# A change to a kernel

A Trainium2 kernel in raw Bass. Each change is traced through the code before it is run; then its result is given, and at the end why.

## The inputs

From the reference program:

~~~python
kernel_name = 'mk_audio_tower_d1_tok_audfeat256_r4_4c1b69'
~~~

The reference program's inputs, by name, type and shape:

~~~text
x: float32 [8, 4, 375]
L0_tok_W1: float32 [64, 4]
L0_tok_b1: float32 [64]
L0_tok_W2: float32 [64, 64]
L0_tok_b2: float32 [64]
L0_tok_W3: float32 [64, 4]
L0_tok_b3: float32 [64]
L0_tok_W4: float32 [64, 64]
L0_tok_b4: float32 [64]
L0_attn_edge_index: int32 [2, 16384]
L0_attn_edge_attr: float32 [16384, 3]
L0_attn_Wq: float32 [64, 64]
L0_attn_bq: float32 [64]
L0_attn_Wk: float32 [64, 64]
L0_attn_bk: float32 [64]
L0_attn_Wv: float32 [64, 64]
L0_attn_bv: float32 [64]
L0_attn_Wo: float32 [64, 64]
L0_attn_bo: float32 [64]
L0_attn_We: float32 [3, 8]
L0_attn_be: float32 [8]
L0_ffn_W_gat: float32 [64, 16]
L0_ffn_att_src: float32 [4, 4]
L0_ffn_att_dst: float32 [4, 4]
L0_ffn_b_gat: float32 [16]
L0_ffn_ln_gamma: float32 [16]
L0_ffn_ln_beta: float32 [16]
L0_ffn_W1: float32 [4, 64, 128]
L0_ffn_b1: float32 [4, 128]
L0_ffn_W2: float32 [4, 128, 64]
L0_ffn_b2: float32 [4, 64]
L0_ffn_edge_index: int32 [2, 262144]
~~~

## The kernel

This version passes the check below. Parts that the changes do not touch are left out, as marked.

~~~python
from contextlib import ExitStack
from itertools import chain
import numpy as np
import concourse.bass as bass
from concourse import mybir
F32 = mybir.dt.float32
F16 = mybir.dt.float16
BF16 = mybir.dt.bfloat16
I32 = mybir.dt.int32
ALU = mybir.AluOpType
ACT = mybir.ActivationFunctionType
AX = mybir.AxisListType.X
MAX_ALL = bass.bass_isa.ReduceOp.max
B, DIN, L, D = 8, 4, 375, 64
STEPS = 8
H, HD = 8, 8
M = B * L
P = 125
KT = L // P
NT = M // P
GH, EX = 4, 4
GF = GH * EX
# ... lines 23 to 31 left out
CAP = 104
OWN_PARTS, OWN_KEEP = 8, 24
RANKS = 8
# ... lines 35 to 42 stand in the diff
GROUP = 64
PART, KEEP = 128, 24
# ... lines 45 to 49 left out
NPART = JG // PART
WIDE, MORE = 1024, 16
NWIDE = JG // WIDE
KEPT = NPART * KEEP + NWIDE * MORE
HOTS = KEPT // 16
LO, HI = 64, 47
HALF_IOTA = 192
FINDS = (L + 7) // 8
RES = 2 * GH + GF
# ... lines 59 to 61 left out
MAX_ROW = BIAS_ROW + 3
MAX_PARTS = 2
ONES_ROW = 3 * H
def constants():
# ... lines 66 to 75 left out
        for part in range(3):
# ... lines 77 to 83 left out
    scale = np.ones((128, 1), np.float32)
# ... lines 85 to 94 left out
def graph_transformer_block(nc, x, w_step, w_in, w_mix, w_c,
# ... lines 96 to 100 left out
    with ctx:
        def sb(name, shape, dt=F32):
            return ctx.enter_context(nc.sbuf_tensor(name, shape, dt))
        def sem(name):
# ... lines 105 to 112 stand in the diff
        wstep = sb("wstep", [128, 128])
        win = sb("win", [128, 128])
# ... lines 115 to 118 left out
        eps = sb("eps", [128, 1])
# ... lines 120 to 124 left out
        vecs = sb("vecs", [128, 5, GF])
# ... lines 126 to 135 left out
        part = sb("part", [128, 1])
# ... lines 137 to 141 left out
        def view(first, at, shape, dt=F32):
# ... lines 143 to 152 left out
        stat = sb("stat", [128, 4, NT])
# ... lines 154 to 171 left out
        on = view(5, 9 * L, [KT, D])
# ... lines 173 to 185 left out
        bias = sb("bias", [128, KT, H])
# ... lines 187 to 204 left out
        src_idx = sb("src_idx", [128, CAP], I32)
# ... lines 206 to 213 left out
        packed_i, below_i, real_src = (search_words[:, k * REALS:(k + 1) * REALS].bitcast(I32) for k in range(3))
        real_tmp, real_tile, real_own = (hot_words[:, 2 * k * REALS:2 * (k + 1) * REALS].bitcast(F32) for k in range(3))
# ... lines 216 to 228 stand in the diff
        flags = sb("flags", [128, 6])
        clamped = sb("clamped", [128, NT])
        clampT = sb("clampT", [128, 128])
        counts = sb("counts", [HI, LO])
        node_counts = sb("node_counts", [NT, P])
        got = state[:, :, :].rearrange("p a b -> p (a b)")[:, 0:CAP * (GF + GH)].rearrange(
            "p (c f) -> p c f", f=GF + GH)
# ... lines 236 to 244 left out
        gprod = sb("gprod", [128, NT, GF])
        sums = sb("sums", [128, NT])
        lastrow = sb("lastrow", [128, GF + GH])
        ends = sb("ends", [128, NT, RES])
# ... lines 249 to 251 left out
        s1, s2, s3, s4 = (sb(f"s{k}", [128, NT, GH]) for k in range(1, 5))
# ... lines 253 to 263 left out
        wts = sb("wts", [128, 3, NT, GH])
        gnum = sb("gnum", [128, NT, GF])
        gsq = sb("gsq", [128, NT, GF])
        own_row = sb("own_row", [128, 1])
        gate = sb("gate", [128, NT, EX])
        other_num = sb("other_num", [128, NT, GF])
        other_den = sb("other_den", [128, NT, GH])
        beta = sb("beta", [128, EX])
        wins = sb("wins", [128, NT, EX])
        pairs_won = sb("pairs_won", [128, 3, NT, EX])
        hid = tok_x[:, 0:EX, :]
        pairs = view(0, 0, [B // 2, L])
        yexp = view(0, 0, [NT, EX, D])
        wide = view(3, 0, [CAP * NT])
        res = view(5, 0, [CAP, RES])
# ... lines 279 to 296 left out
        hist_done = sem("hist_done")
        counts_sunk = sem("counts_sunk")
        counts_folded = sem("counts_folded")
        counts_ready = sem("counts_ready")
# ... lines 301 to 321 left out
        var_ready = sem("var_ready")
        std_ready = sem("std_ready")
# ... lines 324 to 364 left out
        y_copied = sem("y_copied")
        exp_in = sem("exp_in")
        exp_out = sem("exp_out")
        res_ready = sem("res_ready")
# ... lines 369 to 374 stand in the diff
        flags_ready = sem("flags_ready")
# ... lines 376 to 387 left out
        g_res_out = sem("g_res_out")
# ... lines 389 to 397 stand in the diff
        block = ctx.enter_context(nc.Block())
        class Own:
            def __init__(self, eng, own):
                self.eng, self.own, self.n = eng, own, 0
            def did(self, ins):
                ins.then_inc(self.own, 1)
                self.n += 1
            def settle(self):
                self.eng.wait_ge(self.own, self.n)
# ... lines 407 to 409 left out
        def if_lists_overflowed(eng, body, at_end=None):
            eng.wait_ge(over_ready, 1)
            over = eng.value_load(over_i[0:1, 0:1], min_val=0, max_val=1)
            with eng.If(over > 0):
                with eng.Fori(0, E_GAT // GROUP) as i:
                    body(i)
                if at_end:
# ... lines 417 to 427 stand in the diff
        N_WEIGHTS = 10
# ... lines 429 to 439 left out
        def order(ahead, behind=1):
# ... lines 441 to 460 left out
        def bc(ap, axis, shape):
            return ap.unsqueeze(axis).to_broadcast(shape)
# ... lines 463 to 478 left out
        def _(sp):
            sp.dma_start(tgt_i[:, :], att_tgt).then_inc(tgt_in, 16)
            for k in range(2):
                sp.dma_start(search[:, k, JA:], c_iota[:, k * HALF_IOTA:(k + 1) * HALF_IOTA]).then_inc(tgt_in, 16)
            sp.dma_start(iota[:, :], c_iota).then_inc(tgt_in, 16)
            sp.dma_start(part[:, :], c_part).then_inc(tgt_in, 16)
            sp.dma_start(dst_i, gat_dst).then_inc(edges_in, 16)
            sp.dma_start(src_i, gat_src).then_inc(edges_in, 16)
            sp.wait_ge(zeros_set, 1)
            sp.dma_start(exchange.rearrange("(p s) a -> p (s a)", p=P), own_tab[0:P, :]).then_inc(exchange_zeroed, 16)
            for a, b_ in ((sel[:, :, :, :, :], c_sel), (ext[:, :, :], c_ext), (q_ones[:, :], c_q_ones),
                          (eyeb[:, :], c_eyeb), (qk_scale[:, :], c_scale)):
                sp.dma_start(a, b_).then_inc(consts_in, 16)
            for a, b_ in ((wqk[:, :], w_qk), (wv[:, :], w_v), (wo[:, :], w_o), (wgat[:, :], w_gat),
# ... lines 493 to 496 left out
                sp.dma_start(a, b_).then_inc(weights_in, 16)
            with sp.Fori(0, B // 2) as i:
                for par in range(2):
                    for g, done in enumerate((max0_in, max1_in)):
                        sp.wait_ge(maxT_ready, 4 * i + 2 * par + g + 1)
                        for r in range(2):
                            for w in range(2):
                                to, at = 64 * w + MAX_ROW, (2 * w + r) * MAX_PARTS
                                sp.dma_start(qst[to:to + MAX_PARTS, par, 2 * g + r, :], maxT[at:at + MAX_PARTS, g, :]).then_inc(done, 16)
            sp.wait_ge(tab_ready, 1)
# ... lines 507 to 529 stand in the diff
                    flat = a.rearrange("(o p) j -> o (p j)", o=1)
                    sp.dma_start(raw_i[:, k, :], flat[:, bass.ds(i * GROUP, GROUP)].to_broadcast([128, GROUP])).then_inc(g_raw_in, 16)
# ... lines 532 to 539 stand in the diff
        @block.gpsimd
        def _(pool):
# ... lines 542 to 559 left out
            pool.tensor_scalar(f_count, src_i, float(LAST), NOT_COUNTED, ALU.is_lt, ALU.mult).then_inc(counts_keyed, 1)
# ... lines 561 to 575 left out
            def gather_rows(first, end, done):
                for c in range(first, end):
                    pool.indirect_dma_start(
                        out=got[:, c, :], out_offset=None, in_=node_rows,
                        in_offset=bass.IndirectOffsetOnAxis(ap=src_idx[:, c:c + 1], axis=0)).then_inc(done, 16)
            def gather_ends(first, end, done, table=edge_rows, idx=end_idx):
                for t in range(first, end):
                    pool.indirect_dma_start(
                        out=ends[:, t, :], out_offset=None, in_=table,
                        in_offset=bass.IndirectOffsetOnAxis(ap=idx[:, t:t + 1], axis=0)).then_inc(done, 16)
            pool.wait_ge(lists_ready, 1)
            pool.wait_ge(tab_out, 16)
            gather_rows(0, NEAR - 4, gathered)
# ... lines 589 to 592 left out
                    in_offset=bass.IndirectOffsetOnAxis(ap=pack_idx[:, k:k + 1], axis=0)).then_inc(packed_in, 16)
            gather_rows(NEAR - 4, NEAR, gathered)
# ... lines 595 to 605 stand in the diff
                pool.sem_clear(done)
                pool.sem_inc(tell, 1)
            def group_rows(i):
# ... lines 609 to 611 left out
                take(pool, g_res_out, 16)
# ... lines 613 to 623 stand in the diff
                rows = slice(32 * (b // 2), 32 * (b // 2) + n)
# ... lines 625 to 630 left out
            def quarter(b, r, way):
                at = 64 * (way ^ turned(b, r - 1))
# ... lines 633 to 663 left out
            def mix_up(b, stop):
                at = 64 * turned(b, STEPS - 1)
                return pe.matmul(mixed(b), wmix[at:at + 64, :], state[at:at + 64, b, 0:L], start=False, stop=stop)
            def mix_down(b, stop):
                at = 64 - 64 * turned(b, STEPS - 1)
# ... lines 669 to 700 left out
            def pass_through(kind, par, half, i, b, made):
# ... lines 702 to 733 left out
                elif kind in ("pv0", "pv1"):
                    first = H // 2 if kind == "pv0" else 0
# ... lines 736 to 892 left out
        def _(act):
# ... lines 894 to 932 left out
            def passed(kind, par, half, i, b):
# ... lines 934 to 945 left out
                elif kind in ("q0", "q1", "q2", "q3"):
                    act.wait_ge(misc_full, 2 * half + (i + 1))
                    act.activation(qst[:, par, int(kind[1]), :], ps[:, bank, 0:L], ACT.Identity,
                                   bias=q_ones[:, 0:1]).then_inc(free, 1)
# ... lines 950 to 983 left out
            def row_stats(b, piece):
                for k in range(KT):
# ... lines 986 to 990 left out
                    else:
                        act.activation(scrap, row, ACT.Square, bias=stat[0:P, 0, t], accum_out=sums[0:P, t]).then_inc(stats_ready, 1)
# ... lines 993 to 1012 left out
            act.sem_inc(exp_done, 2)
# ... lines 1014 to 1022 left out
            def exponentials(n, out_, in_):
                act.wait_ge(exp_in, n)
                act.activation(out_, in_, ACT.Exp).then_inc(exp_out, 1)
# ... lines 1026 to 1033 left out
            def group_exponentials(i):
# ... lines 1035 to 1037 left out
                act.activation(wts[0:P, 0:2, :, :], wts[0:P, 0:2, :, :], ACT.Exp).then_inc(g_exp_out, 1)
            def other_weights():
                act.activation(wts[0:P, 1:3, :, :], wts[0:P, 1:3, :, :], ACT.Exp).then_inc(g_exp_out, 1)
            def other_weights_again():
                take(act, g_exp_in, 1)
# ... lines 1043 to 1055 stand in the diff
            did, settle = own.did, own.settle
            did(v.memset(state[:, :, 0:1], 0.0))
            v.memset(state[:, :, L + 1:L + 2], 0.0).then_inc(state_zeroed, 1)
            did(v.memset(eps[:, :], EPS))
            did(v.memset(flags[:, :], 0.0))
# ... lines 1061 to 1067 stand in the diff
                did(v.tensor_copy(search[:, k, 0:JA], tgt_i[:, :]))
            did(v.tensor_scalar(own_row[:, :], part[:, :], float(JA) / RANKS, float(JA), ALU.mult, ALU.add))
            did(v.tensor_scalar(lane_no[:, :], part[:, :], 1.0 / RANKS, None, ALU.mult))
            for k in range(PACKS):
                did(v.tensor_scalar(place_no[:, k:k + 1], part[:, :], 1.0 / RANKS, 128.0 * k - NOWHERE, ALU.mult, ALU.add))
# ... lines 1073 to 1101 left out
            def real_edges():
# ... lines 1103 to 1114 left out
                v.sem_inc(keys_done, 1)
# ... lines 1116 to 1187 left out
            def count_steps():
# ... lines 1189 to 1204 left out
                for r in range(MORE // 8):
                    at = NPART * KEEP + 8 * NWIDE * r
# ... lines 1207 to 1230 left out
            list_work = chain(lane_steps(), count_steps())
# ... lines 1232 to 1314 left out
            def owner_steps():
                v.wait_ge(table_in, 16)
                for r in range(OWN_KEEP // 8):
                    yield from eighths_round(r)
                lowest = own_some.rearrange("p (q k) -> p q k", q=OWN_PARTS)[:, :, OWN_KEEP - 1]
                did(v.tensor_reduce(flags[0:P, 1:2], lowest, AX, ALU.max))
                settle()
                for c in range(0, CAP, 8):
                    owner_round(c)
                    yield
                did(v.tensor_copy(flags[0:P, 2:3], own_list[0:P, CAP - 1:CAP]))
                settle()
                did(v.tensor_reduce(flags[:, 3:4], flags[:, 0:3], AX, ALU.max))
                settle()
                for k in (4, 5):
                    did(v.tensor_tensor(flags[:, 3:4], flags[:, 3:4], flags[:, k:k + 1], ALU.max))
                    settle()
                yield
# ... lines 1333 to 1347 stand in the diff
                v.sem_inc(ends_known, 1)
            def lanes_of_places():
                v.wait_ge(starts_done, 1)
                start, end = over_cols[0:P, 1:2], over_cols[0:P, 2:3]
                did(v.tensor_copy(start, ps[0:P, 4, 0:1]))
                did(v.tensor_tensor(end, ps[0:P, 4, 0:1], over_cols[0:P, 0:1], ALU.add))
                did(v.tensor_scalar(picks[0:P, EXTRA + 1:EXTRA + 2], ps[0:P, 4, 0:1], -NOWHERE, None, ALU.add))
# ... lines 1355 to 1364 left out
                v.sem_inc(flags_ready, 1)
# ... lines 1366 to 1385 left out
            def spread_in():
                v.wait_ge(spread_done, 1)
                half = EXTRA // 2
                for j in range(2):
                    did(v.tensor_copy(got[0:P, SPLIT + j * half:SPLIT + (j + 1) * half, :],
# ... lines 1391 to 1397 stand in the diff
                v.wait_ge(cut, 2 * b + 1)
                v.tensor_copy(parts[:, 1, :], rest[:, :]).then_inc(cut, 1)
                v.wait_ge(cut, 2 * b + 2)
                v.tensor_tensor(parts[:, 2, :], rest[:, :], parts[:, 1, :], ALU.subtract).then_inc(parts_ready, 1)
            def cut_maxima(g, b):
                v.wait_ge(max_done, b * (KT * H) + KT * (4 * g + 4))
                high, low = (nparts[0:P, g, :, :, :, c] for c in range(MAX_PARTS))
                top = negmax[0:P, :, 4 * g:4 * g + 4].rearrange("p k (r w) -> p k w r", w=2)
                v.tensor_copy(high, top).then_inc(ncut, 1)
                v.wait_ge(ncut, 2 * b + g + 1)
                v.tensor_tensor(low, top, high, ALU.subtract).then_inc(negmax_ready, 1)
            def passed(kind, par, half, i, b):
# ... lines 1410 to 1412 left out
                elif kind in ("norm0", "norm1"):
# ... lines 1414 to 1416 left out
                    v.reciprocal(rden[0:P, :, :], turned[:, :, :, HD]).then_inc(rden_ready, 1)
# ... lines 1418 to 1421 left out
                elif kind == "out":
# ... lines 1423 to 1427 left out
                    v.sem_inc(free, 1)
            def maxima(n, head, bank):
                for t in range(KT):
                    v.wait_ge(score_full, n * KT + (t + 1))
                    v.tensor_reduce(negmax[0:P, t:t + 1, head], ps[0:P, bank + t, 0:L], AX, ALU.max, negate=True).then_inc(max_done, 1)
# ... lines 1433 to 1450 left out
            def variances(first, end):
                t = slice(first * KT, end * KT)
                v.wait_ge(stats_ready, 2 * KT * end)
                v.tensor_scalar(stat[0:P, 2, t], sums[0:P, t], 1.0 / D, EPS, ALU.mult, ALU.add).then_inc(var_ready, 1)
            def normalise_again(first, end, n):
                v.wait_ge(std_ready, n)
                did(v.reciprocal(stat[0:P, 1, first * KT:end * KT], stat[0:P, 3, first * KT:end * KT]))
                settle()
                for t in range(first * KT, end * KT):
                    ins = v.tensor_scalar(xn[0:P, t, :], h[0:P, t, :], stat[0:P, 0, t:t + 1], stat[0:P, 1, t:t + 1],
                                          ALU.add, ALU.mult)
                    if t % KT == KT - 1:
                        ins.then_inc(xn_ready, 1)
            def turn(b, par, half, i, ahead, behind=1):
                for kind, k, off in order(ahead, behind):
                    if kind == "step" and ahead:
                        maxima((b + 1) * H + k, k + 1 - 2 * (k % 2), 0)
                    elif kind in ("cut0", "cut1"):
# ... lines 1469 to 1475 stand in the diff
                        passed(kind, (par + off) % 2, half, i, b + off)
                        i = i + 1
                        if not ahead and (kind, off) == ("norm1", 0):
                            normalise_again(0, SOON, 1)
# ... lines 1480 to 1486 stand in the diff
            variances(SOON, B)
# ... lines 1488 to 1490 left out
            hg = ps[0:P, 7, 0:NT * GF].rearrange("p (t f) -> p t f", t=NT)
            r16 = [P, NT, GF]
            def by_head(ap):
                return ap.rearrange("p t (h e) -> p t h e", h=GH)
# ... lines 1495 to 1499 left out
            v.sem_inc(tab_ready, 1)
            v.tensor_tensor(gprod[0:P, :, :], hg, bc(vecs[0:P, 1, :], 1, r16), ALU.mult).then_inc(gat_read, 1)
# ... lines 1502 to 1516 left out
            def hot_group(i):
                if i > 1:
                    v.wait_ge(hist_done, i - 1)
                js = slice(16 * i, 16 * i + 16)
                v.tensor_tensor(hot_lo[:, i % 2, :, :], bc(lo_h[:, js], 2, [128, 16, LO]),
                                bc(iota_ps[:, 0:LO], 1, [128, 16, LO]), ALU.is_equal)
                v.tensor_tensor(hot_hi[:, i % 2, :, :], bc(hi_h[:, js], 2, [128, 16, HI]),
                                bc(iota_ps[:, 0:HI], 1, [128, 16, HI]), ALU.is_equal).then_inc(hot_ready, 1)
            def expert_output(n):
                b, e = divmod(n, EX)
                v.wait_ge(y_full, n + EX + 1)
# ... lines 1528 to 1540 stand in the diff
            def clamped_scores():
                v.wait_ge(lastrow_in, 16)
                did(v.tensor_tensor(e_self, tab[0:P, :, GF:GF + GH], adst[0:P, :, :], ALU.add))
                settle()
                did(v.scalar_tensor_tensor(out=e_self, in0=e_self, scalar=0.2, in1=e_self, op0=ALU.mult, op1=ALU.max))
                did(v.tensor_tensor(e_clamp, adst[0:P, :, :], bc(lastrow[0:P, GF:GF + GH], 1, r4), ALU.add))
# ... lines 1547 to 1609 left out
            def ask_exp(n):
                v.sem_inc(exp_in, 1)
                v.wait_ge(exp_out, n)
            def part_sums(k, done, n, c0, c1):
                v.wait_ge(done, n)
                for step, _ in enumerate(edge_sums(c0, c1, lambda: v.wait_ge(exp_out, k))):
                    if step == 0:
                        settle()
                        v.sem_inc(exp_in, 1)
                    yield
                v.sem_inc(res_ready, 1)
# ... lines 1621 to 1627 stand in the diff
            hot_group(0)
# ... lines 1629 to 1631 left out
            v.tensor_reduce(flag_row[0:1, 0:1], ps[0:1, 5, 0:128], AX, ALU.max).then_inc(over_own, 1)
# ... lines 1633 to 1635 left out
            v.sem_inc(y_copied, 2)
            for n in range(ROUNDS):
                expert_output(n)
                if n + 1 < HOTS:
# ... lines 1640 to 1642 left out
                if n == SPREAD:
# ... lines 1644 to 1664 stand in the diff
            did(v.tensor_copy(clamped[0:P, :], ps[0:P, 7, 320:320 + NT]))
# ... lines 1666 to 1668 left out
            did(v.tensor_reduce(beta[0:P, :], vecs[0:P, 4, :].rearrange("p (h e) -> p e h", h=GH), AX, ALU.add))
# ... lines 1670 to 1676 stand in the diff
                v.sem_inc(g_exp_in, 1)
                take(v, g_exp_out, 1)
            r4 = [P, NT, GH]
            def group_sums(i):
                v.sem_clear(vec)
                own.n = 0
                v.sem_inc(g_next, 1)
# ... lines 1684 to 1723 left out
                v.sem_inc(g_lists, 1)
# ... lines 1725 to 1728 left out
                v.sem_inc(g_res, 1)
# ... lines 1730 to 1744 left out
                for part_, k in ((acc, 0), (ends, 1)):
                    did(v.tensor_tensor(part_[0:P, :, GH:2 * GH], part_[0:P, :, GH:2 * GH], wts[0:P, k, :, :], ALU.mult))
                    did(v.tensor_tensor(by_head(part_[0:P, :, 2 * GH:RES]), by_head(part_[0:P, :, 2 * GH:RES]),
                                        bc(wts[0:P, k, :, :], 3, [P, NT, GH, EX]), ALU.mult))
                settle()
                did(v.tensor_tensor(acc[0:P, :, GH:RES], acc[0:P, :, GH:RES], ends[0:P, :, GH:RES], ALU.add))
                settle()
            counted = own.n
# ... lines 1753 to 1758 stand in the diff
                did(v.memset(acc[0:P, :, 0:GH], NEG))
# ... lines 1760 to 1764 left out
                did(v.tensor_copy(ends[0:P, :, :], acc[0:P, :, :]))
                did(v.memset(has_real[0:P, :], 1.0))
                settle()
                clamped_scores()
# ... lines 1769 to 1855 stand in the diff
            L0_attn_edge_index, L0_attn_edge_attr, L0_attn_Wq, L0_attn_bq, L0_attn_Wk, L0_attn_bk, L0_attn_Wv,
# ... lines 1857 to 1908 left out
~~~

## The check

Each version is built for the chip and then run in the instruction-level simulator with its race detector on. The run must end, and the outputs must be finite and agree with the reference within bounds. A version can fail by a data race, a semaphore race, a deadlock, NaN or inf, wrong values, a read of memory that it has not written, or a refusal by the build. The simulator fills memory that was never written with NaN and refuses most reads of bytes that still belong to an earlier tile. The race detector takes semaphore waits and drains, with what follows from them, as order. Queue order serves between TensorE's matmuls and transposes, except in the row-tile case below; on another engine it does not order a compute instruction's write after an earlier compute instruction's read, whatever the distance. It also counts as data races, when nothing orders them, two engines on one PSUM bank and 32-partition quadrant, reads included; two matmuls from different row tiles of one tiling mode into one bank and quadrant; and two Pool instructions in which different Q7 cores both read or both write the same 16 partitions, the cores being counted from each operand's start partition. A wait on an engine's compute instruction covers its earlier compute instructions. Most reads of SBUF or PSUM bytes last written under another tensor's name are refused, padding included.

## Change 1, to the kernel above

~~~diff
--- before.py
+++ after.py
@@ -35,8 +35,8 @@
 SLOTS = 128 * RANKS
 SRC_BITS, TILE_BITS = 12, 5
 SKIP = float(P * SLOTS + 72000)
-NEAR, SPLIT = 52, 76
-TOP, MID = 14, 8
+NEAR, SPLIT = 60, 76
+TOP, MID = 11, 7
 EXTRA = CAP - SPLIT
 PACKS = 2
 NOWHERE = 1000.0
@@ -105,8 +105,7 @@
             return ctx.enter_context(nc.semaphore(name))
         exchange = nc.dram_tensor("exchange", (P * SLOTS, 1), F32, kind="Internal").ap()
         node_rows = nc.dram_tensor("node_rows", (M, GF + GH), F32, kind="Internal").ap()
-        near_rows = nc.dram_tensor("near_rows", (P * NEAR, RES), F32, kind="Internal").ap()
-        middle_rows = nc.dram_tensor("middle_rows", (P * SPLIT, RES), F32, kind="Internal").ap()
+        part_rows = nc.dram_tensor("part_rows", (P * CAP, RES), F32, kind="Internal").ap()
         count_rows = nc.dram_tensor("count_rows", (HI * LO, 1), F32, kind="Internal").ap()
         edge_rows = nc.dram_tensor("edge_rows", (P * CAP, RES), F32, kind="Internal").ap()
         ps = ctx.enter_context(nc.psum_tensor("ps", [128, 8, 512], F32))
@@ -216,13 +215,12 @@
         low_i, code_i = (spare[:, k * KEPT:(k + 1) * KEPT].bitcast(I32) for k in (2, 3))
         node_i = search[:, :, :].rearrange("p a b -> p (a b)")[:, 0:KEPT].bitcast(I32)
         endf = sb("endf", [128, 2, NT])
-        near_idx = sb("near_idx", [128, NT], I32)
-        middle_idx = sb("middle_idx", [128, NT], I32)
+        part_idx = sb("part_idx", [128, NT], I32)
         pack_idx = sb("pack_idx", [128, PACKS], I32)
         lane_no = sb("lane_no", [128, 1])
         place_no = sb("place_no", [128, PACKS])
         place_col = sb("place_col", [128, PACKS])
-        over_cols = sb("over_cols", [128, 3])
+        over_cols = sb("over_cols", [128, 6])
         end_idx = sb("end_idx", [128, NT], I32)
         has_real = sb("has_real", [128, NT])
         ones_of = sb("ones_of", [128, NT])
@@ -369,6 +367,7 @@
         near_out = sem("near_out")
         middle_out = sem("middle_out")
         late_out = sem("late_out")
+        ends_late = sem("ends_late")
         ends_in = sem("ends_in")
         out_ready = sem("out_ready")
         out_done = sem("out_done")
@@ -389,9 +388,6 @@
         g_ends_in = sem("g_ends_in")
         ones_set = sem("ones_set")
         xT_ones_set = sem("xT_ones_set")
-        gates_ready = sem("gates_ready")
-        act_weighed = sem("act_weighed")
-        pool_weighed = sem("pool_weighed")
         cut = sem("cut")
         ncut = sem("ncut")
         rden_ready = sem("rden_ready")
@@ -417,11 +413,11 @@
                     at_end()
         SOON = B - 2
         ROUNDS_AHEAD = 3
-        PIECES = {2: (2, 0, 0, 1, 3, 0, 1, 0), 1: (1, 0, 1, 1, 3, 1, 1, 0), 0: (3, 3, 3, 3, 3, 3, 3, 3)}
+        PIECES = {2: (2, 0, 0, 1, 2, 0, 1, 0), 1: (1, 0, 1, 1, 3, 1, 1, 0), 0: (3, 3, 3, 3, 3, 3, 3, 3)}
         ROUNDS = B * EX
-        SPREAD = 16
-        NEAR_EXP, MID_EXP, LATE_EXP = 20, 27, 29
-        FOLD = 29
+        SPREAD = 19
+        NEAR_EXP, MID_EXP, LATE_EXP = 23, 27, 29
+        FOLD = 27
         N_CONSTS = 5
         TOK_ORDER = (0, 2, 4, 6, 1, 3, 5, 7)
         C_BANK, VAR_BANK = (0, 1, 3, 4), (5, 2, 5, 2)
@@ -507,23 +503,18 @@
             sp.dma_start(node_rows.rearrange("(t p) f -> p t f", p=P), tab[0:P, :, :]).then_inc(tab_out, 16)
             sp.wait_ge(tab_out, 16)
             sp.dma_start(lastrow[:, :], node_rows[LAST:LAST + 1, :].to_broadcast([128, GF + GH])).then_inc(lastrow_in, 16)
-            def rows_of(table):
-                return table.rearrange("(p c) f -> p c f", p=P)
-            near, middle, late = slice(0, NEAR), slice(NEAR, SPLIT), slice(SPLIT, CAP)
+            def part_out(c0, c1, done):
+                sp.dma_start(part_rows[P * c0:P * c1, :].rearrange("(p c) f -> p c f", p=P), res[0:P, c0:c1, :]).then_inc(done, 16)
             sp.wait_ge(res_ready, 1)
-            sp.dma_start(rows_of(near_rows), res[0:P, near, :]).then_inc(near_out, 16)
-            sp.wait_ge(near_out, 16)
-            sp.dma_start(rows_of(middle_rows)[:, near, :], res[0:P, near, :]).then_inc(middle_out, 16)
-            sp.dma_start(rows_of(edge_rows)[:, near, :], res[0:P, near, :]).then_inc(late_out, 16)
+            part_out(0, NEAR, near_out)
             sp.wait_ge(res_ready, 2)
-            sp.dma_start(rows_of(middle_rows)[:, middle, :], res[0:P, middle, :]).then_inc(middle_out, 16)
-            sp.dma_start(rows_of(edge_rows)[:, middle, :], res[0:P, middle, :]).then_inc(late_out, 16)
-            sp.wait_ge(res_ready, 3)
-            sp.dma_start(rows_of(edge_rows)[:, late, :], res[0:P, late, :]).then_inc(late_out, 16)
+            part_out(NEAR, SPLIT, middle_out)
             sp.wait_ge(counts_ready, 1)
             sp.dma_start(count_rows.rearrange("(h l) a -> h (l a)", h=HI), counts[:, :]).then_inc(counts_out, 16)
             sp.wait_ge(counts_out, 16)
             sp.dma_start(node_counts[:, :], count_rows[0:M, :].rearrange("(t p) a -> t (p a)", p=P)).then_inc(counts_in, 16)
+            sp.wait_ge(res_ready, 3)
+            part_out(SPLIT, CAP, late_out)
             def group_in(i):
                 take(sp, g_next, 1)
                 for k, a in enumerate((gat_src, gat_dst)):
@@ -532,8 +523,7 @@
                 take(sp, g_res, 1)
                 sp.dma_start(edge_rows.rearrange("(p c) f -> p c f", p=P), res[0:P, :, :]).then_inc(g_res_out, 16)
             if_lists_overflowed(sp, group_in)
-            for half in range(2):
-                t = slice(half * NT // 2, (half + 1) * NT // 2)
+            for half, t in enumerate((slice(TOP, NT), slice(0, TOP))):
                 sp.wait_ge(out_ready, half + 1)
                 sp.dma_start(out.rearrange("b (k p) d -> p (b k) d", p=P)[:, t, :], h[0:P, t, :]).then_inc(out_done, 16)
             sp.wait_ge(out_done, 32)
@@ -595,11 +585,11 @@
             gather_rows(NEAR, SPLIT, gathered_mid)
             pool.wait_ge(ends_known, 1)
             pool.wait_ge(near_out, 16)
-            gather_ends(TOP, NT, ends_in, near_rows, near_idx)
-            pool.wait_ge(middle_out, 32)
-            gather_ends(MID, TOP, ends_in, middle_rows, middle_idx)
-            pool.wait_ge(late_out, 48)
-            gather_ends(0, MID, ends_in)
+            gather_ends(TOP, NT, ends_in, part_rows[0:P * NEAR, :], part_idx)
+            pool.wait_ge(middle_out, 16)
+            gather_ends(MID, TOP, ends_late, part_rows[0:P * SPLIT, :], part_idx)
+            pool.wait_ge(late_out, 16)
+            gather_ends(0, MID, ends_late, part_rows, part_idx)
             def landed(done, n, tell):
                 pool.wait_ge(done, 16 * n)
                 pool.dma_reset(range(done.num, done.num + 1))
@@ -613,11 +603,6 @@
                 gather_ends(0, NT, g_ends_gathered)
                 landed(g_ends_gathered, NT, g_ends_in)
             if_lists_overflowed(pool, group_rows)
-            pool.wait_ge(gates_ready, 1)
-            for half, e in ((0, 3), (1, 3)):
-                t = slice(half * NT // 2, (half + 1) * NT // 2)
-                pool.tensor_tensor(yexp[0:P, t, e, :], yexp[0:P, t, e, :], bc(gate[0:P, t, e], 2, [P, NT // 2, D]),
-                                   ALU.mult).then_inc(pool_weighed, 1)
         @block.tensor
         def _(pe):
             def ones_and_x(b, n):
@@ -1043,13 +1028,11 @@
                 other_weights()
             exponentials(4, wts[0:P, 1:3, :, :], wts[0:P, 1:3, :, :])
             if_lists_overflowed(act, group_exponentials, other_weights_again)
-            exponentials(5, wts[0:P, 0:2, :, :], wts[0:P, 0:2, :, :])
-            act.wait_ge(var_ready, 3)
-            act.activation(stat[0:P, 3, :], stat[0:P, 0, :], ACT.Sqrt, scale=1.0 / GF, bias=eps[0:P, 0:1]).then_inc(std_ready, 1)
-            exponentials(6, gate[0:P, :, :], gate[0:P, :, :])
-            act.wait_ge(gates_ready, 1)
-            for t in range(NT):
-                act.activation(yexp[0:P, t, 2, :], yexp[0:P, t, 2, :], ACT.Copy, scale=gate[0:P, t, 2:3]).then_inc(act_weighed, 1)
+            for k, t in enumerate((slice(TOP, NT), slice(0, TOP))):
+                exponentials(5 + 2 * k, wts[0:P, 0:2, t, :], wts[0:P, 0:2, t, :])
+                act.wait_ge(var_ready, 3 + k)
+                act.activation(stat[0:P, 3, t], stat[0:P, 0, t], ACT.Sqrt, scale=1.0 / GF, bias=eps[0:P, 0:1]).then_inc(std_ready, 1)
+                exponentials(6 + 2 * k, gate[0:P, t, :], gate[0:P, t, :])
         @block.vector
         def _(v):
             own = Own(v, vec)
@@ -1061,7 +1044,7 @@
             did(v.memset(ones_of[:, :], 1.0))
             did(v.memset(biasT[:, :], 1.0))
             did(v.memset(adst_e[:, :, :], 0.0))
-            for idx in (src_idx, end_idx, near_idx, middle_idx):
+            for idx in (src_idx, end_idx, part_idx):
                 did(v.memset(idx[:, :], 0))
             v.wait_ge(tgt_in, 80)
             for k in range(2):
@@ -1333,15 +1316,26 @@
                 decode()
                 v.sem_inc(lists_ready, 1)
             def nearer_ends():
-                did(v.tensor_scalar(over_cols[0:P, 1:2], part[0:P, :], float(NEAR) / RANKS, None, ALU.mult))
-                did(v.tensor_scalar(over_cols[0:P, 2:3], part[0:P, :], float(SPLIT) / RANKS, None, ALU.mult))
+                at = s1[0:P, :, 0]
+                did(v.tensor_scalar(over_cols[0:P, 3:4], part[0:P, :], float(NEAR) / RANKS, None, ALU.mult))
+                did(v.tensor_scalar(over_cols[0:P, 4:5], part[0:P, :], float(SPLIT - 2 * NEAR) / RANKS, float((P - 1) * NEAR), ALU.mult, ALU.add))
+                did(v.tensor_scalar(over_cols[0:P, 5:6], part[0:P, :], float(EXTRA + NEAR - SPLIT) / RANKS, float((P - 1) * (SPLIT - NEAR)),
+                                    ALU.mult, ALU.add))
+                did(v.tensor_scalar(at[:, TOP:NT], endf[0:P, 1, TOP:NT], float(NEAR - 1), None, ALU.min))
+                did(v.tensor_scalar(at[:, MID:TOP], endf[0:P, 1, MID:TOP], float(SPLIT - 1), None, ALU.min))
+                did(v.tensor_copy(at[:, 0:MID], endf[0:P, 1, 0:MID]))
                 did(v.tensor_scalar(over_cols[0:P, 0:1], endf[0:P, 0, 0:1], -float(SPLIT), 0.0, ALU.add, ALU.max))
                 did(v.tensor_copy(picks[0:P, 0:EXTRA], src_idx[0:P, SPLIT:CAP]))
                 did(v.tensor_copy(picks[0:P, EXTRA:EXTRA + 1], lane_no[0:P, :]))
                 settle()
                 v.tensor_scalar(below_me[0:P, 0:P], iota[0:P, 0:P], lane_no[0:P, 0:1], None, ALU.is_gt).then_inc(extra_counted, 1)
-                did(v.tensor_scalar(near_idx[0:P, :], endf[0:P, 1, :], float(NEAR - 1), over_cols[0:P, 1:2], ALU.min, ALU.add))
-                did(v.tensor_scalar(middle_idx[0:P, :], endf[0:P, 1, :], float(SPLIT - 1), over_cols[0:P, 2:3], ALU.min, ALU.add))
+                in_middle, in_last = s1[0:P, :, 1], s1[0:P, :, 2]
+                did(v.tensor_scalar(in_middle, at, float(NEAR), over_cols[0:P, 4:5], ALU.is_ge, ALU.mult))
+                did(v.tensor_scalar(in_last, at, float(SPLIT), over_cols[0:P, 5:6], ALU.is_ge, ALU.mult))
+                settle()
+                did(v.scalar_tensor_tensor(out=at, in0=at, scalar=over_cols[0:P, 3:4], in1=in_middle, op0=ALU.add, op1=ALU.add))
+                settle()
+                did(v.tensor_tensor(part_idx[0:P, :], at, in_last, ALU.add))
                 did(v.tensor_scalar(flags[0:P, 0:1], endf[0:P, 0, TOP:TOP + 1], float(NEAR), None, ALU.is_gt))
                 did(v.tensor_scalar(flags[0:P, 1:2], endf[0:P, 0, MID:MID + 1], float(SPLIT), None, ALU.is_gt))
                 settle()
@@ -1391,7 +1385,7 @@
                                       ps[0:P, 4 + j, 192:192 + half * (GF + GH)].rearrange("p (c f) -> p c f", f=GF + GH)))
                 settle()
                 v.sem_inc(spread_read, 1)
-            list_work = chain(list_work, owner_steps())
+            own_work = chain(list_work, owner_steps())
             def make_parts(b, written):
                 v.wait_ge(*written)
                 v.tensor_tensor(rest[:, :], qk32[:, :], parts[:, 0, :], ALU.subtract).then_inc(cut, 1)
@@ -1469,7 +1463,7 @@
                         cut_maxima(int(kind[3]), b + off)
                     elif kind == "extra":
                         for _ in range(PIECES[ahead][k]):
-                            next(list_work, None)
+                            next(list_work if ahead == 2 else own_work, None)
                         if not ahead and k == H - 1:
                             variances(0, SOON)
                     elif kind not in PRIVATE:
@@ -1480,7 +1474,7 @@
             for q in range(B // 2):
                 v.wait_ge(*freed(0, row_at[q]))
             turns(v, turn, unrolled=True)
-            for _ in list_work:
+            for _ in own_work:
                 pass
             v.wait_ge(even_free, (N_SHARED + 1) // 2)
             v.wait_ge(odd_free, N_SHARED // 2)
@@ -1528,13 +1522,6 @@
                 v.tensor_tensor(yexp[0:P, b * KT:(b + 1) * KT, e, :],
                                 ps[0:P, 4 + e % 2, 0:KT * D].rearrange("p (k d) -> p k d", k=KT),
                                 bc(b2s[0:P, e, :], 1, [P, KT, D]), ALU.add).then_inc(y_copied, 1)
-            def differences(first, end):
-                v.wait_ge(y_copied, end * EX + 2)
-                t = slice(first * KT, end * KT)
-                for e in range(1, EX):
-                    did(v.tensor_tensor(yexp[0:P, t, e, :], yexp[0:P, t, e, :], yexp[0:P, t, 0, :], ALU.subtract))
-                    yield
-                did(v.tensor_tensor(h[0:P, t, :], h[0:P, t, :], yexp[0:P, t, 0, :], ALU.add))
             r4 = [P, NT, GH]
             r44 = [P, NT, GH, EX]
             e_self, e_clamp, e_real, mask = (s[0:P, :, :] for s in (s1, s2, s3, s4))
@@ -1621,7 +1608,6 @@
             near = part_sums(1, gathered, 16 * NEAR, 0, NEAR)
             middle = part_sums(2, gathered_mid, 16 * (SPLIT - NEAR), NEAR, SPLIT)
             late = part_sums(3, spread_read, 1, SPLIT, CAP)
-            most, rest_ = differences(0, 6), differences(6, B)
             targets = NT // 2
             segment_ends()
             nearer_ends()
@@ -1644,21 +1630,22 @@
                     spread_rows()
                     next(near)
                     spread_in()
-                elif SPREAD < n <= SPREAD + 3:
-                    next(near, None)
-                elif 23 <= n <= 26:
+                elif n == SPREAD + 1:
+                    for _ in near:
+                        pass
+                elif n == 23:
+                    next(middle)
+                elif 24 <= n < 27:
                     next(middle, None)
-                    if n == 26:
-                        next(late)
-                elif n > 26:
+                elif n >= 27:
                     next(late, None)
-                    if n == 27:
-                        v.wait_ge(hist_done, HOTS)
-                        v.tensor_copy(clampT[0:2 * HI, :], ps[0:2 * HI, 7, 0:2 * LO]).then_inc(counts_sunk, 1)
-                    if n == FOLD + 1:
-                        v.wait_ge(counts_folded, 1)
-                        v.tensor_copy(counts[:, :], ps[0:HI, 7, 256:256 + LO]).then_inc(counts_ready, 1)
-            for work in (near, middle, late, most, rest_):
+                if n == HOTS:
+                    v.wait_ge(hist_done, HOTS)
+                    v.tensor_copy(clampT[0:2 * HI, :], ps[0:2 * HI, 7, 0:2 * LO]).then_inc(counts_sunk, 1)
+                elif n == FOLD + 1:
+                    v.wait_ge(counts_folded, 1)
+                    v.tensor_copy(counts[:, :], ps[0:HI, 7, 256:256 + LO]).then_inc(counts_ready, 1)
+            for work in (middle, late):
                 for _ in work:
                     pass
             v.wait_ge(counts_turned, 1)
@@ -1670,7 +1657,7 @@
             did(v.tensor_copy(wins[0:P, :, :], bc(iota[0:P, 0:EX], 1, [P, NT, EX])))
             settle()
             did(v.tensor_scalar(beta[0:P, :], beta[0:P, :], 1.0 / GH, None, ALU.mult))
-            v.wait_ge(ends_in, 16 * NT)
+            v.wait_ge(ends_in, 16 * (NT - TOP))
             settle()
             def ask_group_exp():
                 settle()
@@ -1753,6 +1740,7 @@
             v.wait_ge(over_ready, 1)
             over = v.value_load(over_i[0:1, 0:1], min_val=0, max_val=1)
             with v.If(over > 0):
+                v.wait_ge(ends_late, 16 * TOP)
                 did(v.memset(acc[0:P, :, :], 0.0))
                 did(v.memset(clamped[0:P, :], 0.0))
                 settle()
@@ -1769,87 +1757,89 @@
                 other_sums(ask_group_exp)
                 v.sem_inc(vec, counted - own.n)
             own.n = counted
-            did(v.tensor_tensor(e_real, ends[0:P, :, 0:GH], bc(endf[0:P, 1, :], 2, r4), ALU.add))
+            def finish(k, t):
+                n = t.stop - t.start
+                some4, some16, some44 = [P, n, GH], [P, n, GF], [P, n, GH, EX]
+                real, top, other = e_real[:, t, :], e_clamp[:, t, :], mask[:, t, :]
+                did(v.tensor_tensor(real, ends[0:P, t, 0:GH], bc(endf[0:P, 1, t], 2, some4), ALU.add))
+                settle()
+                did(v.tensor_tensor(top, other, real, ALU.max))
+                settle()
+                for m, e_ in enumerate((real, other)):
+                    did(v.tensor_tensor(wts[0:P, m, t, :], e_, top, ALU.subtract))
+                settle()
+                v.sem_inc(exp_in, 1)
+                v.wait_ge(exp_out, 5 + 2 * k)
+                did(v.tensor_tensor(real, ends[0:P, t, GH:2 * GH], wts[0:P, 0, t, :], ALU.mult))
+                did(v.tensor_tensor(other_den[0:P, t, :], other_den[0:P, t, :], wts[0:P, 1, t, :], ALU.mult))
+                did(v.tensor_tensor(by_head(gnum[0:P, t, :]), by_head(ends[0:P, t, 2 * GH:RES]), bc(wts[0:P, 0, t, :], 3, some44), ALU.mult))
+                settle()
+                did(v.scalar_tensor_tensor(out=real, in0=real, scalar=1e-16, in1=other_den[0:P, t, :], op0=ALU.add, op1=ALU.add))
+                did(v.tensor_tensor(by_head(gprod[0:P, t, :]), by_head(other_num[0:P, t, :]), bc(wts[0:P, 1, t, :], 3, some44), ALU.mult))
+                settle()
+                did(v.reciprocal(real, real))
+                did(v.tensor_tensor(gnum[0:P, t, :], gnum[0:P, t, :], gprod[0:P, t, :], ALU.add))
+                settle()
+                did(v.tensor_tensor(by_head(gnum[0:P, t, :]), by_head(gnum[0:P, t, :]), bc(real, 3, some44), ALU.mult))
+                settle()
+                did(v.tensor_tensor(gnum[0:P, t, :], gnum[0:P, t, :], bc(vecs[0:P, 2, :], 1, some16), ALU.add))
+                settle()
+                did(v.tensor_reduce(stat[0:P, 0, t], gnum[0:P, t, :], AX, ALU.add))
+                settle()
+                did(v.scalar_tensor_tensor(out=gnum[0:P, t, :], in0=bc(stat[0:P, 0, t], 2, some16), scalar=-1.0 / GF, in1=gnum[0:P, t, :],
+                                           op0=ALU.mult, op1=ALU.add))
+                settle()
+                did(v.tensor_tensor(gsq[0:P, t, :], gnum[0:P, t, :], gnum[0:P, t, :], ALU.mult))
+                settle()
+                v.tensor_reduce(stat[0:P, 0, t], gsq[0:P, t, :], AX, ALU.add).then_inc(var_ready, 1)
+                did(v.tensor_tensor(gprod[0:P, t, :], gnum[0:P, t, :], bc(vecs[0:P, 3, :], 1, some16), ALU.mult))
+                settle()
+                did(v.tensor_reduce(s1[0:P, t, :], gprod[0:P, t, :].rearrange("p t (h e) -> p t e h", h=GH), AX, ALU.add))
+                v.wait_ge(std_ready, 3 + k)
+                did(v.reciprocal(stat[0:P, 1, t], stat[0:P, 3, t]))
+                settle()
+                sc = s2[0:P, t, :]
+                did(v.tensor_tensor(s1[0:P, t, :], s1[0:P, t, :], bc(stat[0:P, 1, t], 2, some4), ALU.mult))
+                settle()
+                did(v.scalar_tensor_tensor(out=sc, in0=s1[0:P, t, :], scalar=1.0 / GH, in1=bc(beta[0:P, :], 1, some4),
+                                           op0=ALU.mult, op1=ALU.add))
+                settle()
+                did(v.tensor_reduce(stat[0:P, 0, t], sc, AX, ALU.max))
+                settle()
+                v.tensor_tensor(gate[0:P, t, :], sc, bc(stat[0:P, 0, t], 2, some4), ALU.subtract).then_inc(exp_in, 1)
+                for d in range(1, EX):
+                    did(v.tensor_tensor(pairs_won[0:P, d - 1, t, 0:EX - d], sc[:, :, 0:EX - d], sc[:, :, d:EX], ALU.is_ge))
+                for d in range(1, EX):
+                    won = pairs_won[0:P, d - 1, t, 0:EX - d]
+                    settle()
+                    did(v.tensor_tensor(wins[0:P, t, 0:EX - d], wins[0:P, t, 0:EX - d], won, ALU.add))
+                    settle()
+                    did(v.tensor_tensor(wins[0:P, t, d:EX], wins[0:P, t, d:EX], won, ALU.subtract))
+                settle()
+                did(v.tensor_scalar(s3[0:P, t, :], wins[0:P, t, :], 2.0, None, ALU.is_ge))
+                settle()
+                v.wait_ge(exp_out, 6 + 2 * k)
+                did(v.tensor_tensor(gate[0:P, t, :], gate[0:P, t, :], s3[0:P, t, :], ALU.mult))
+                settle()
+                did(v.tensor_reduce(stat[0:P, 0, t], gate[0:P, t, :], AX, ALU.add))
+                settle()
+                did(v.reciprocal(stat[0:P, 1, t], stat[0:P, 0, t]))
+                settle()
+                did(v.tensor_tensor(gate[0:P, t, :], gate[0:P, t, :], bc(stat[0:P, 1, t], 2, some4), ALU.mult))
+                settle()
+                for e in range(EX):
+                    for j in range(t.start, t.stop):
+                        ins = v.scalar_tensor_tensor(out=h[0:P, j, :], in0=yexp[0:P, j, e, :], scalar=gate[0:P, j, e:e + 1],
+                                                     in1=h[0:P, j, :], op0=ALU.mult, op1=ALU.add)
+                        if e < EX - 1 or j < t.stop - 1:
+                            did(ins)
+                        else:
+                            ins.then_inc(out_ready, 1)
+                    settle()
+            finish(0, slice(TOP, NT))
+            v.wait_ge(ends_late, 16 * TOP)
             settle()
-            did(v.tensor_tensor(e_clamp, mask, e_real, ALU.max))
-            settle()
-            for k, e_ in enumerate((e_real, mask)):
-                did(v.tensor_tensor(wts[0:P, k, :, :], e_, e_clamp, ALU.subtract))
-            settle()
-            v.sem_inc(exp_in, 1)
-            v.wait_ge(exp_out, 5)
-            did(v.tensor_tensor(e_real, ends[0:P, :, GH:2 * GH], wts[0:P, 0, :, :], ALU.mult))
-            did(v.tensor_tensor(other_den[0:P, :, :], other_den[0:P, :, :], wts[0:P, 1, :, :], ALU.mult))
-            did(v.tensor_tensor(by_head(gnum[0:P, :, :]), by_head(ends[0:P, :, 2 * GH:RES]), bc(wts[0:P, 0, :, :], 3, r44), ALU.mult))
-            settle()
-            did(v.scalar_tensor_tensor(out=e_real, in0=e_real, scalar=1e-16, in1=other_den[0:P, :, :], op0=ALU.add, op1=ALU.add))
-            did(v.tensor_tensor(by_head(gprod[0:P, :, :]), by_head(other_num[0:P, :, :]), bc(wts[0:P, 1, :, :], 3, r44), ALU.mult))
-            settle()
-            did(v.reciprocal(e_real, e_real))
-            did(v.tensor_tensor(gnum[0:P, :, :], gnum[0:P, :, :], gprod[0:P, :, :], ALU.add))
-            settle()
-            did(v.tensor_tensor(by_head(gnum[0:P, :, :]), by_head(gnum[0:P, :, :]), bc(e_real, 3, r44), ALU.mult))
-            settle()
-            did(v.tensor_tensor(gnum[0:P, :, :], gnum[0:P, :, :], bc(vecs[0:P, 2, :], 1, r16), ALU.add))
-            settle()
-            did(v.tensor_reduce(stat[0:P, 0, :], gnum[0:P, :, :], AX, ALU.add))
-            settle()
-            did(v.scalar_tensor_tensor(out=gnum[0:P, :, :], in0=bc(stat[0:P, 0, :], 2, r16), scalar=-1.0 / GF, in1=gnum[0:P, :, :],
-                                       op0=ALU.mult, op1=ALU.add))
-            settle()
-            did(v.tensor_tensor(gsq[0:P, :, :], gnum[0:P, :, :], gnum[0:P, :, :], ALU.mult))
-            settle()
-            v.tensor_reduce(stat[0:P, 0, :], gsq[0:P, :, :], AX, ALU.add).then_inc(var_ready, 1)
-            did(v.tensor_tensor(gprod[0:P, :, :], gnum[0:P, :, :], bc(vecs[0:P, 3, :], 1, r16), ALU.mult))
-            settle()
-            did(v.tensor_reduce(s1[0:P, :, :], gprod[0:P, :, :].rearrange("p t (h e) -> p t e h", h=GH), AX, ALU.add))
-            v.wait_ge(std_ready, 3)
-            did(v.reciprocal(stat[0:P, 1, :], stat[0:P, 3, :]))
-            settle()
-            sc = s2[0:P, :, :]
-            did(v.tensor_tensor(s1[0:P, :, :], s1[0:P, :, :], bc(stat[0:P, 1, :], 2, r4), ALU.mult))
-            settle()
-            did(v.scalar_tensor_tensor(out=sc, in0=s1[0:P, :, :], scalar=1.0 / GH, in1=bc(beta[0:P, :], 1, r4),
-                                       op0=ALU.mult, op1=ALU.add))
-            settle()
-            did(v.tensor_reduce(stat[0:P, 0, :], sc, AX, ALU.max))
-            settle()
-            v.tensor_tensor(gate[0:P, :, :], sc, bc(stat[0:P, 0, :], 2, [P, NT, EX]), ALU.subtract).then_inc(exp_in, 1)
-            for d in range(1, EX):
-                did(v.tensor_tensor(pairs_won[0:P, d - 1, :, 0:EX - d], sc[:, :, 0:EX - d], sc[:, :, d:EX], ALU.is_ge))
-            for d in range(1, EX):
-                won = pairs_won[0:P, d - 1, :, 0:EX - d]
-                settle()
-                did(v.tensor_tensor(wins[0:P, :, 0:EX - d], wins[0:P, :, 0:EX - d], won, ALU.add))
-                settle()
-                did(v.tensor_tensor(wins[0:P, :, d:EX], wins[0:P, :, d:EX], won, ALU.subtract))
-            settle()
-            did(v.tensor_scalar(s3[0:P, :, :], wins[0:P, :, :], 2.0, None, ALU.is_ge))
-            settle()
-            v.wait_ge(exp_out, 6)
-            did(v.tensor_tensor(gate[0:P, :, :], gate[0:P, :, :], s3[0:P, :, :], ALU.mult))
-            settle()
-            did(v.tensor_reduce(stat[0:P, 0, :], gate[0:P, :, :], AX, ALU.add))
-            settle()
-            did(v.reciprocal(stat[0:P, 1, :], stat[0:P, 0, :]))
-            settle()
-            v.tensor_tensor(gate[0:P, :, :], gate[0:P, :, :], bc(stat[0:P, 1, :], 2, [P, NT, EX]), ALU.mult).then_inc(gates_ready, 1)
-            v.wait_ge(gates_ready, 1)
-            halves = [slice(half * NT // 2, (half + 1) * NT // 2) for half in range(2)]
-            for t in halves:
-                did(v.tensor_tensor(yexp[0:P, t, 1, :], yexp[0:P, t, 1, :], bc(gate[0:P, t, 1], 2, [P, NT // 2, D]), ALU.mult))
-            for half, e in ((0, 1), (1, 1), (0, 3), (0, 2), (1, 3), (1, 2)):
-                    t = halves[half]
-                    settle()
-                    if e == 2:
-                        v.wait_ge(act_weighed, (half + 1) * (NT // 2))
-                    elif e == 3:
-                        v.wait_ge(pool_weighed, half + 1)
-                    ins = v.tensor_tensor(h[0:P, t, :], h[0:P, t, :], yexp[0:P, t, e, :], ALU.add)
-                    if e != 2:
-                        did(ins)
-                    else:
-                        ins.then_inc(out_ready, 1)
+            finish(1, slice(0, TOP))
 _ARGS = ("x", "w_step", "w_in", "w_mix", "w_c", "att_tgt", "att_attr", "w_qk", "w_v", "w_o", "w_e",
          "w_gat", "att_vec", "w1", "b2", "w2", "gat_src", "gat_dst")
 def layouts(x, L0_tok_W1, L0_tok_b1, L0_tok_W2, L0_tok_b2, L0_tok_W3, L0_tok_b3, L0_tok_W4, L0_tok_b4,
~~~

### Trace

1. Diff in order.
- Constants: NEAR 52→60, TOP 14→11, MID 8→7. SPLIT=76, EXTRA=28, CAP=104; NT=24, P=125.
- DRAM: `near_rows`, `middle_rows` become `part_rows` (13000 rows).
- SBUF: `part_idx` replaces two index tiles; `over_cols` grows to 6 columns.
- Semaphores: `ends_late` added; `gates_ready`, `act_weighed`, `pool_weighed` removed.
- Schedule: PIECES, SPREAD=19, NEAR_EXP=23, FOLD=27.
- SP: three part writes, the counts before the last one, uneven output halves.
- Pool: gathers from `part_rows`; expert weighting gone.
- ACT: tail runs twice over tile slices; weighting gone.
- Vector: index arithmetic in `s1`, `own_work`, no `differences`, new round schedule, `finish` called twice.

2. Does the index match the new layout? `part_out` stores slot c of lane p at row P*c0 + p*(c1-c0) + (c-c0). `part` holds 8p, since `lane_no` is part/RANKS. Column 3 is 60p. Column 4 is -44p + 124*60. For c=60, p=2: 120 + 60 + (7440-88) = 7532; the layout gives 7500 + 2*16 + 0 = 7532. Column 5 is 12p + 124*16. For c=76, p=2: 120+76+7352+(24+1984) = 9556; the layout gives 9500 + 56 = 9556. The formulas agree.

3. Are the table slices respected? Tiles 11..23 are clipped to 59, so both masks are zero and the largest row is 124*60+59 = 7499, inside `part_rows[0:P * NEAR, :]`. Tiles 7..10 are clipped to 75, largest row 7500+124*16+15 = 9499, inside 9500. Tiles 0..6 use the full table. Each slice begins at row 0. Partitions 125..127 hold the memset 0. Values stay far below 2^24, so the fp32 arithmetic going into int32 is exact.

4. Is the new arithmetic ordered on Vector? `at` and `over_cols` are written, `settle()` follows, the masks are read and written, `settle()`, the in-place `scalar_tensor_tensor`, `settle()`, then `part_idx`. The settle after the flags precedes `v.sem_inc(ends_known, 1)`, and Pool waits on that before gathering. One point is exposed: `at` reads `endf[0:P, 1, ...]` ahead of the function's first settle, where the earlier index lines came after it. The body of `segment_ends` is left out. `end_idx` must have come from the same ends, which suggests a settle inside, but no printed line shows it. The same reservation covers earlier use of `s1`; `clamped_scores` in its printed call rewrites `s1`, and its main-path call is not printed.

5. DRAM order. SP writes [0,7500) to `near_out`, [7500,9500) to `middle_out`, [9500,13000) to `late_out`, one DMA each, 16 each. Pool waits 16 on each in turn, and a gather's slice never covers a region still being written: the near gather reads below 7500 while the middle write goes above. The Trainium skill (DMA: Bandwidth & Descriptors) says that only the full increment shows that data has landed, and each part has its own semaphore here. Closed.

6. `ends` counts. `ends_in` gets 13*16=208 and Vector waits 16*(24-11)=208. `ends_late` gets 4*16+7*16=176 and the wait is 16*11=176, a full total, so the order in which those gathers finish is immaterial. `finish(0)` reads tiles 11..23 only; gathers still in flight write tiles 0..10. The overflow branch, which copies the whole of `ends`, waits `ends_late` first, and that wait also implies `late_out` done before `res` is rewritten.

7. Can the round schedule hang? Near: exp_in=1 at Vector n=19, drain at n=20 needs exp_out 1 from ACT round 23. Before, the wait could arise at n=17 with NEAR_EXP 20: distance 3 in both. Vector has copied round 20 before draining, so Vector holds nothing that PE needs for round 23's first product, as far as printed. Middle: asked at 23, waited at 24, ACT at 27, unchanged. Late: asked at 27, waited at 28, ACT at 29. ACT held at 29 needs Vector's round 27, whose hidden rows ACT finished earlier. The PE and ACT loops are left out; the distance to ask shrinks from 3 to 2, and no printed line makes round 27 depend on ACT's 29.

8. Counts. KEPT/16 gives 13 per 1024 columns, since (8*24+16)/16 = 13. JG is not printed; the former wait at n=27 suggests HOTS=26. Vector at n=26 waits `hist_done` 26 and posts `counts_sunk`. `hot_group(25)` was issued at n=24. FOLD=27 then finds `counts_sunk`, and n=28 reads the fold. HOTS and FOLD+1 differ, so the `elif` skips neither. Moving SP's counts DMA ahead of `res_ready` 3 waits on n=28, which does not depend on the late part's DMA. No cycle appears.

9. `list_work` and `own_work`. The chain and the bare iterator share the same source. `next(list_work if ahead == 2 else own_work, None)` only delays owner steps, and `for _ in own_work` drains the remainder. Nothing is lost or emitted twice.

10. Does `finish` agree with ACT? Order of exp_in: 5 by `sem_inc` after a settle, 6 on the gate subtract, then 7 and 8. ACT runs 5, sqrt at var_ready 3, 6, then 7, sqrt at 4, 8. Vector waits std_ready 3 and 4, after the two earlier increments by ACT. All buffers are sliced by t, so ACT's work on one slice meets no Vector write on it: `stat` row 0 is rewritten only after the std_ready wait, `gate` only after exp_out.

11. Hazards within `finish`. `s2` as `top` is last read in the subtraction, settled, then reused as `sc`. `s3` as `real` is settled before the 2.0 comparison. `gprod` is read in the addition and settled before its rewrite. The two `wins` writes overlap for d=1; for every d there is a settle between them and before the next d.

12. The final sum. Gates are normalised to 1, so adding gate_e*yexp_e over four experts equals the former base plus differences. `yexp` was written with `y_copied` increments and the explicit wait is gone; later `settle()` waits cover earlier Vector instructions. Each j is disjoint, and a settle separates experts. `yexp`, `gate` and `h` are fp32 SBUF from partition 0, and the scalar is [P,1]: legal.

13. Output. The last instruction of e=3, j=23 raises `out_ready` to 1, and SP stores tiles 11..23 while Vector changes 0..10. Then j=10 raises it to 2. The two slices cover all 24 tiles. Every printed wait for the removed semaphores went with its increment.

14. Weighing. No fault is shown in the printed lines. The riskiest new access is `at` reading `endf` row 1 before the first settle, whose closing line is not printed; next is the reduced late distance. For the accesses that can be checked, `v.wait_ge(ends_late, 16 * TOP)` and the settles close the partial gathers. Tighter list bounds only send more data to the fallback, which still looks correct. The forecast is a pass, with a Vector race in `nearer_ends` as the alternative.

Verdict before the run: it passes the check (chance of passing: 79 in 100).

### Result

The version passed the check.

## Why change 1 passed

A near version failed with a semaphore race:

~~~text
SemaphoreRace: SP (I-120) increments semaphore 190:rows_out from 16 to 32 and is not ordered after Pool (I-748)'s wait for it >= 16, which can be met by SP (I-118) (incremented it to 16) and also by this update: on hardware the wait may pass after either.
~~~

From that version to this one:

~~~diff
--- before.py
+++ after.py
@@ -365,5 +365,7 @@
         exp_out = sem("exp_out")
         res_ready = sem("res_ready")
-        rows_out = sem("rows_out")
+        near_out = sem("near_out")
+        middle_out = sem("middle_out")
+        late_out = sem("late_out")
         ends_late = sem("ends_late")
         ends_in = sem("ends_in")
@@ -502,10 +504,10 @@
             sp.wait_ge(tab_out, 16)
             sp.dma_start(lastrow[:, :], node_rows[LAST:LAST + 1, :].to_broadcast([128, GF + GH])).then_inc(lastrow_in, 16)
-            def part_out(c0, c1):
-                sp.dma_start(part_rows[P * c0:P * c1, :].rearrange("(p c) f -> p c f", p=P), res[0:P, c0:c1, :]).then_inc(rows_out, 16)
+            def part_out(c0, c1, done):
+                sp.dma_start(part_rows[P * c0:P * c1, :].rearrange("(p c) f -> p c f", p=P), res[0:P, c0:c1, :]).then_inc(done, 16)
             sp.wait_ge(res_ready, 1)
-            part_out(0, NEAR)
+            part_out(0, NEAR, near_out)
             sp.wait_ge(res_ready, 2)
-            part_out(NEAR, SPLIT)
+            part_out(NEAR, SPLIT, middle_out)
             sp.wait_ge(counts_ready, 1)
             sp.dma_start(count_rows.rearrange("(h l) a -> h (l a)", h=HI), counts[:, :]).then_inc(counts_out, 16)
@@ -513,5 +515,5 @@
             sp.dma_start(node_counts[:, :], count_rows[0:M, :].rearrange("(t p) a -> t (p a)", p=P)).then_inc(counts_in, 16)
             sp.wait_ge(res_ready, 3)
-            part_out(SPLIT, CAP)
+            part_out(SPLIT, CAP, late_out)
             def group_in(i):
                 take(sp, g_next, 1)
@@ -583,7 +585,10 @@
             gather_rows(NEAR, SPLIT, gathered_mid)
             pool.wait_ge(ends_known, 1)
-            for n, (first, end, c1, done) in enumerate(((TOP, NT, NEAR, ends_in), (MID, TOP, SPLIT, ends_late), (0, MID, CAP, ends_late))):
-                pool.wait_ge(rows_out, 16 * (n + 1))
-                gather_ends(first, end, done, part_rows[0:P * c1, :], part_idx)
+            pool.wait_ge(near_out, 16)
+            gather_ends(TOP, NT, ends_in, part_rows[0:P * NEAR, :], part_idx)
+            pool.wait_ge(middle_out, 16)
+            gather_ends(MID, TOP, ends_late, part_rows[0:P * SPLIT, :], part_idx)
+            pool.wait_ge(late_out, 16)
+            gather_ends(0, MID, ends_late, part_rows, part_idx)
             def landed(done, n, tell):
                 pool.wait_ge(done, 16 * n)
~~~

The riskiest place was the handover from SP's stores of `part_rows` to Pool's indirect gathers. Three stores feed three gathers that start at different times, so Pool must know which store has landed. In the passing version each store raises its own semaphore: `part_out(0, NEAR, near_out)`, `part_out(NEAR, SPLIT, middle_out)`, `part_out(SPLIT, CAP, late_out)`. Pool waits for 16 on each, which only that store can supply.

The near version put all three on `rows_out` and had Pool wait for `16 * (n + 1)`. SP did not wait on Pool, or on the first store, before issuing the second. The message names SP (I-118) raising `rows_out` to 16, SP (I-120) raising it from 16 to 32, and Pool's wait (I-748) for >= 16, which either may meet. I-118 is likely the store of slots 0 to NEAR and I-120 that of NEAR to SPLIT.

The rule comes from the message, and the DMA page gives the hardware reason: a DMA's increment arrives as up to 16 separate completions, so with two DMAs in flight on one semaphore the later one's early completions can fill the count before the earlier one's data has landed. The gather below row P * NEAR could then read rows not yet stored. That harm on a chip was not run.

The trace in hindsight. The forecast was right. Step 5 decided it: "each part has its own semaphore here" is the line that the near version lacked, and the step cited the full-increment rule. Recounted: rows 7500, 9500 and 13000; indices 7532 and 9556; largest near row 7499; 13 × 16 = 208 on `ends_in`; 11 × 16 = 176 on `ends_late`. All hold. Step 6 misreads one line: the printed copy in the overflow branch, `v.tensor_copy(ends[0:P, :, :], acc[0:P, :, :])`, writes the whole of `ends` from `acc`; the `ends_late` wait stands before that write all the same. Step 4 rested on the unprinted body of `segment_ends` for `endf`, and steps 7 and 8 on unprinted PE and ACT loops and on a HOTS of 26 inferred, not printed. The pass settles, for the simulator, the doubts about a race on `endf` or `s1` and about a hang in the rounds.

To carry over. When one table is written by several DMAs that may be in flight together and a reader starts on each part in turn, check that each part has its own semaphore; on a shared one, a wait for less than the total can be met by a later part's increments.
